# A change to a kernel

A Trainium2 kernel in raw Bass. Each change is traced through the code before it is run; then its result is given, and at the end why.

## The inputs

From the reference program:

~~~python
kernel_name = 'mk_prb_d1_jaxref_r8_6170c3'
~~~

The reference program's inputs, by name, type and shape:

~~~text
L0_attn_x: float32 [4, 1024, 128]
L0_attn_w_attn: float32 [128, 2056]
L0_attn_w_proj: float32 [1024, 128]
L0_attn_ln_w: float32 [64]
L0_ffn_ln_g: float32 [128]
L0_ffn_ln_b: float32 [128]
L0_ffn_Wr: float32 [128, 7]
L0_ffn_W1: float32 [7, 128, 512]
L0_ffn_W3: float32 [7, 128, 512]
L0_ffn_W2: float32 [7, 512, 128]
L0_ffn_W1s: float32 [128, 512]
L0_ffn_W3s: float32 [128, 512]
L0_ffn_W2s: float32 [512, 128]
~~~

## The kernel

This version passes the check below. Parts that the changes do not touch are left out, as marked.

~~~python
import math
from contextlib import ExitStack
import numpy as np
import concourse.bass as bass
from concourse import mybir
from concourse.alu_op_type import AluOpType as ALU
B, T, C = 4, 1024, 128
NB = 8
NBLK = B * NB
KVH = 8
HD = 64
NE = 7
# ... lines 13 to 20 left out
C_TOK, C_SEL, NCONST = 2640, 2672, 2736
PAIRS, NA, BATCH, HS = ((0, 1), (2, 3), (6, 7)), 8, 5, 130
# ... lines 23 to 25 left out
ORDER = (0, 2, 1, 3)
STEPS = ((1, 1), (1, 2), (0, 0), (1, 0), (2, 0), (2, 1), (3, 0), (3, 1), (3, 2), (3, 3))
DIAGONAL, LATER = [STEPS.index((w, 0)) for w in range(4)], [k for k, step in enumerate(STEPS) if step[1]]
SEARCHED = DIAGONAL[:1] + LATER
# ... lines 30 to 61 stand in the diff
def spread(rows):
    items = [(at + by * a + then * b, o, kind, a, b) for o, (kind, at, by, then, na, nb) in enumerate(rows)
             for a in range(na) for b in range(nb)]
    return [(kind, a, b) for _, _, kind, a, b in sorted(items)]
class Passed:
    def __init__(self, engine):
        self.engine, self.at = engine, {}
    def wait_ge(self, sem, value):
        if self.at.get(sem.name, 0) < value:
            self.engine.wait_ge(sem, value)
            self.at[sem.name] = value
def pair_of(s):
    p, k = divmod(s, 10)
# ... lines 75 to 77 left out
def valued(s):
    p, k = divmod(s, 10)
# ... lines 80 to 85 left out
def wanted(kind, i, p):
    if kind in ("k", "v", "swapk", "keys"):
        return p % 2 == 0 and p > 0
    if kind in ("wp", "ss", "scales", "roots", "spread", "tops", "rows"):
# ... lines 90 to 95 stand in the diff
        return p > 0
    if kind in ("decay", "select"):
        return p > 0 or i > 1
    return True
# ... lines 100 to 102 left out
    for kind, ticks in more:
        items += [(T0 + at, len(table), kind, c, 0) for c, at in enumerate(ticks)]
    return [(t, kind, p, i) for t, _, kind, p, i in sorted(items)]
def job_of(kind, p, i):
    if kind in ("k", "v", "swapk", "keys", "wp", "ss", "scales", "roots", "spread", "tops", "rows"):
        return kind, p // 2, i
    if kind in ("xe", "up", "down", "weights", "combine"):
        return kind, EXPERT_PAIRS.index(p), i
    return kind, p, i
PE_JOBS = [(t, job_of(kind, p, i)) for t, kind, p, i in agenda(PE_AT)]
FIRST = [(kind, 0, a) for kind, a, b in spread(PE_FIRST) if kind in ("q", "k", "v")]
FLIPS = ("xe", "ss")
# ... lines 115 to 118 left out
    bank, before, last = {}, {}, {}
# ... lines 120 to 123 left out
    for n, (job, banks) in enumerate(order):
# ... lines 125 to 129 left out
        before[job] = [(last.get(b), b) for b in banks]
# ... lines 131 to 134 left out
def block_program(nc, x, w_qkv, w_gate, wvT, w_proj, ln_w2, ln_g, ln_b, wr, w1, w3, w2, w1s, w3s, w2s, const,
# ... lines 136 to 139 left out
    v, s, te, g, sy = nc.vector, nc.scalar, nc.tensor, nc.gpsimd, nc.sync
# ... lines 141 to 144 left out
    H_d = nc.dram_tensor("H_d", (B * KVH * NB, 128), f32, kind="Internal").ap()
    ctx = ExitStack()
    with ctx:
# ... lines 148 to 151 left out
        def sems(names):
            return [sem(n) for n in names.split()]
# ... lines 154 to 157 left out
        K_ = sb("consts", NCONST)
        ident, utri, ustr, ones = (K_[:, o:o + 128] for o in (C_ID, C_UT, C_US, C_ONE))
        acc = sb("acc", NBLK * C)
        XT = sb("XT", NBLK * 128)
        W = sb("W", 2048)
        Wp = sb("Wp", 1024)
        GB = sb("GB", 2)
        WR = sb("WR", 16)
# ... lines 166 to 171 left out
        SM = sb("SM", 1024)
        SQ = [sb(f"SQ{i}", 1024) for i in range(2)]
        MR = sb("MR", 256)
# ... lines 175 to 181 stand in the diff
            def take(n):
                a = at[0]
                at[0] += n
                assert at[0] <= NU, at
                return U[:, a:a + n]
            return take
        take = carve(0)
        RAWq, SWPq, RAWk = (take(1024) for _ in range(3))
# ... lines 190 to 205 stand in the diff
        XET, YE = take(384), take(384)
# ... lines 207 to 216 stand in the diff
        GT = [take(2048) for _ in range(2)]
        SIL = [take(512) for _ in range(2)]
        Z0 = GT[1][:, 0:7 * HS].rearrange("p (a c) -> p a c", c=HS)
# ... lines 220 to 230 stand in the diff
        s_g = [sem(f"s_g{i}") for i in range(2)]
        s_rb = [sem(f"s_rb{i}") for i in range(2)]
# ... lines 233 to 251 stand in the diff
            p, k, w, _, i, _ = pair_of(s)
            if i:
                return a_so, 6 * p + sum(n > 0 for _, n in STEPS[:k + 1])
            return (g_dw if w in HEAVY[p] else a_sd), weighed(p, w)
# ... lines 256 to 258 left out
        def read_out(job):
            kind, i = job[0], job[1]
            if kind == "score":
# ... lines 262 to 264 left out
                return (a_sh if w in HEAVY[p] else v_t), weighed(p, w)
            if kind == "q":
                return v_q, 2 * i + job[2] + 1
            if kind == "k":
                return v_k, 2 * i + job[2] + 1
            if kind == "v":
                return a_v, 2 * i + job[2] + 1
            if kind == "ss":
# ... lines 273 to 278 stand in the diff
                n = job[2]
                return (a_esilu, 4 * i + n + 1) if n < 4 else (v_eg, 4 * i + n - 3)
            return a_ye, i + 1
        x_v = x.rearrange("b (k p) c -> b p k c", p=128)
        out_v = out.rearrange("b (k p) c -> b p k c", p=128)
        acc_v = acc[:, :].rearrange("p (b k c) -> p b k c", b=B, k=NB)
        xe_z = xe_d.rearrange("(a p) c -> p a c", p=128)
        ye_z = ye_d.rearrange("(a p) c -> p a c", p=128)
        ye_v = ye_d.rearrange("(b k p) c -> b p k c", b=B, p=128)
# ... lines 288 to 294 stand in the diff
        PRUN = P[5][:, :].rearrange("p (a t) -> p a t", a=2)
        ZT_v = ZT.rearrange("p (b x n) -> p x n b", x=4, n=8)[:, 0]
        RT_v = RT.rearrange("p (b x n) -> p x n b", x=8, n=4)[:, 0]
# ... lines 298 to 307 left out
        def _(eng):
            sp = Passed(eng)
            sy.dma_start(acc_v[:, 0], x_v[0]).then_inc(s_x[0], 16)
            sy.dma_start(K_[:, 0:C_COS], const[:, 0:C_COS]).then_inc(s_c, 16)
            sy.dma_start(WR[:, 0:7], wr).then_inc(s_w, 16)
            sy.dma_start(WR[:, 8:16], w_gate).then_inc(s_w, 16)
            sy.dma_start(GB[:, 0:1], ln_g).then_inc(s_w, 16)
            sy.dma_start(GB[:, 1:2], ln_b).then_inc(s_w, 16)
            sy.dma_start(acc_v[:, 1], x_v[1]).then_inc(s_x[1], 16)
            sy.dma_start(W1S, w1s).then_inc(s_ws, 16)
            sy.dma_start(W3S, w3s).then_inc(s_ws, 16)
            sy.dma_start(W2S.rearrange("p (c n) -> p c n", c=4),
                         w2s.rearrange("(c p) n -> p c n", p=128)).then_inc(s_ws, 16)
            sy.dma_start(acc_v[:, 2], x_v[2]).then_inc(s_x[2], 16)
            sy.dma_start(acc_v[:, 3], x_v[3]).then_inc(s_x[3], 16)
            sy.dma_start(W4[:, :, 0:384], w_qkv).then_inc(s_wp, 16)
            sy.dma_start(wv_.rearrange("p (u n) -> p u n", u=4), wvT).then_inc(s_wp, 16)
# ... lines 325 to 386 left out
            def rows(u):
# ... lines 388 to 393 left out
            def store_roots(u):
                sp.wait_ge(v_rr, u + 1)
# ... lines 396 to 398 left out
                sy.dma_start(R_d[128 * (u % 2):128 * (u % 2) + 128], RR).then_inc(s_rd, 16)
            def spread_roots(u):
                sp.wait_ge(s_rd, 16 * (u + 1))
                sp.wait_ge(p_ss, u + 1)
                for i in range(2):
                    for hd in range(2):
                        sy.dma_start(SQ[i][64 * hd:64 * hd + 64, :].rearrange("p (m q) -> p m q", m=4),
                                     R_v[u % 2, 2 * i + hd].partition_broadcast(64)).then_inc(s_rb[i], 16)
            def place(kind, u, i):
                if kind == "swapq":
                    swap_q(u)
                elif kind == "swapk":
                    swap_k(u)
                elif kind == "keys":
                    copy_keys(u)
                elif kind == "row":
                    load_decay_row(u)
                elif kind == "tops":
                    store_tops(u)
                elif kind == "rows":
                    rows(u)
                elif kind == "roots":
                    store_roots(u)
                elif kind == "spread":
# ... lines 423 to 428 stand in the diff
                    sy.dma_start(YO[:, 1024 * u:1024 * u + 1024].rearrange("p (k c) -> p k c", c=128), ye_v[u]).then_inc(s_yo[u], 16)
# ... lines 430 to 435 stand in the diff
            for _, kind, p, i in agenda(SP_AT, [("load", LOAD_AT), ("store", STORE_AT)]):
                place(*(job_of(kind, p, i) if kind not in ("load", "store") else (kind, p, 0)))
            sp.wait_ge(s_z, 48)
            sp.wait_ge(s_hd, 32)
            sp.wait_ge(s_zy, 64)
            sp.wait_ge(s_ye, 48 * NE)
            sp.wait_ge(s_out, 16 * 8)
            sp.wait_ge(s_sc, 16 * 64)
            sp.wait_ge(s_k, 32 * 16)
            sp.wait_ge(s_rd, 16 * 16)
            sp.wait_ge(s_md, 16 * 16)
# ... lines 447 to 450 left out
        def _(eng):
            pe = Passed(eng)
            def bank_of(job):
                for last, b in BEFORE[job]:
# ... lines 455 to 462 stand in the diff
            def flip(to, src):
                return te.transpose(to, src, ident)
            def product(to, weights, moving, start=True, stop=True):
                for lo in (0, 64):
                    mm = te.matmul(to[lo:lo + 64], weights[:, lo:lo + 64], moving, start=start, stop=stop)
                return mm
            def setup(kind, a, b):
                if kind == "xt":
                    pe.wait_ge(s_c, 16)
                    pe.wait_ge(v_xc, a + 1)
                    pe.wait_ge(a_xt, 2 * a + b)
                    for q in range(4):
                        o = 512 * b + 128 * q
                        tr = te.transpose(P[6][:, 128 * q:128 * q + 128], XC[a % 2][:, o:o + 128], ident)
                    tr.then_inc(p_xt, 1)
                elif kind == "gate":
                    pe.wait_ge(s_w, 64)
                    pe.wait_ge(a_xt, 2 * a + b + 1)
                    for k in range(NB * a + 4 * b, NB * a + 4 * b + 4):
                        mm = te.matmul(P[5][:, 8 * k:8 * k + 8], XT[:, 128 * k:128 * k + 128], WR[:, 8:16],
                                       start=True, stop=True)
                    if b == 1:
                        mm.then_inc(p_gate, 1)
                elif kind == "ht":
# ... lines 487 to 491 left out
                    for q in range(4):
                        tr = te.transpose(P[7][:, 128 * q:128 * q + 128], hn_v[:, NB * a + 4 * b + q, 0:128], ident)
                    tr.then_inc(p_ht, 1)
                elif kind == "rt":
                    pe.wait_ge(a_ht, 2 * a + b + 1)
# ... lines 497 to 503 stand in the diff
                elif kind == "up":
                    i, par = 4 * a + b, b % 2
                    pe.wait_ge(a_ht, a + 1)
                    pe.wait_ge(s_ws, 48)
                    pe.wait_ge(a_silu, i - 1)
                    te.matmul(P[2 * par][:, :], W1S[:, 128 * b:128 * b + 128], hT[:, 512 * a:512 * a + 512],
                              start=True, stop=True).then_inc(p_ca, 1)
                    pe.wait_ge(v_gt, i - 1)
                    te.matmul(P[2 * par + 1][:, :], W3S[:, 128 * b:128 * b + 128], hT[:, 512 * a:512 * a + 512],
                              start=True, stop=True).then_inc(p_cb, 1)
                elif kind == "down":
                    pe.wait_ge(v_add, a)
                    for q in range(2 * b, 2 * b + 2):
                        for f in range(4):
                            pe.wait_ge(v_gt, 4 * a + f + 1)
                            mm = te.matmul(P[4][:, 128 * q:128 * q + 128],
                                           GT[a % 2][:, 512 * f + 128 * q:512 * f + 128 * q + 128],
                                           W2S[:, 128 * f:128 * f + 128], start=f == 0, stop=f == 3)
                    if b == 1:
                        mm.then_inc(p_sd, 1)
                elif kind == "wv":
                    pe.wait_ge(s_wp, 96)
                    for hh in range(2):
# ... lines 527 to 531 left out
                        for u in range(4):
                            mm = te.matmul(P[6 + hh][:, 64 * u:64 * u + 64], wv_[half, 128 * u:128 * u + 128],
                                           K_[half, C_H:C_H + 64], start=True, stop=True)
                        mm.then_inc(p_wv, 1)
                elif kind == "wpe":
# ... lines 537 to 540 left out
                    for hh in range(2):
                        mm = te.matmul(P[6 + a][64 * hh:64 * hh + 64, :], HLm[half, :], wp_v[half, hh],
# ... lines 543 to 563 left out
            def side(job):
                kind = job[0]
                if kind in ("q", "k"):
# ... lines 567 to 569 left out
                    pb = bank_of(job)
                    pe.wait_ge(s_wp, 96)
                    pe.wait_ge(a_xt, 2 * b + 2)
                    mm = product(pb[:, :], W[:, w:w + 128], XT[:, o:o + 512], start=True, stop=True)
                    mm.then_inc(p_q if kind == "q" else p_k, 1)
                elif kind == "v":
                    u, half = job[1:]
                    b, w = u // 4, 512 * (u % 4) + 384
                    pb = bank_of(job)
                    pe.wait_ge(a_xt, 2 * b + 2)
                    pe.wait_ge(a_wv, 2)
                    for q in range(4):
                        o = 1024 * b + 512 * half + 128 * q
                        mm = product(pb[:, 128 * q:128 * q + 128], XT[:, o:o + 128], W[:, w:w + 128], start=True, stop=True)
                    mm.then_inc(p_v, 1)
                elif kind == "ss":
                    u = job[1]
                    pb = bank_of(job)
                    pe.wait_ge(a_sq, 2 * u + 2)
                    pe.wait_ge(s_ct, 16)
                    for i in range(2):
                        for m in range(4):
                            mm = te.matmul(pb[32 * m:32 * m + 32, 0:256], K_[:, C_SEL + 32 * i:C_SEL + 32 * i + 32],
                                           SQ[i][:, 256 * m:256 * m + 256], start=i == 0, stop=i == 1)
                    mm.then_inc(p_ss, 1)
                elif kind == "wp":
                    u, half = job[1:]
                    h = 2 * u % 8
                    pb = bank_of(job)
                    pe.wait_ge(g_n, 2 * u + 2)
                    for q in range(4):
                        o = 512 * half + 128 * q
                        for pp in range(2):
# ... lines 603 to 608 stand in the diff
                    pe.wait_ge(s_xe, 16 * (e + 1))
                    for q in range(3):
                        tr = flip(pb[:, 128 * q:128 * q + 128], XE[e % 2][:, HS * q:HS * q + 128])
                    tr.then_inc(p_xe, 1)
                elif kind == "up":
                    e, n = job[1:]
                    w, f = n // 4, n % 4
                    pb = bank_of(job)
                    pe.wait_ge(a_xet, e + 1)
                    pe.wait_ge(s_ew, 48 * (e + 1))
                    product(pb[:, 0:384], EW[w][:, 128 * f:128 * f + 128], XET, start=True, stop=True).then_inc(p_up, 1)
                else:
                    e = job[1]
                    pb = bank_of(job)
                    for q in range(3):
                        for f in range(4):
                            pe.wait_ge(v_eg, 4 * e + f + 1)
                            mm = product(pb[:, 128 * q:128 * q + 128], GTe[:, 384 * f + 128 * q:384 * f + 128 * q + 128],
                                           EW[2][:, 128 * f:128 * f + 128], start=f == 0, stop=f == 3)
                    mm.then_inc(p_dn, 1)
            def scores(s):
                p, k, w, m, i, blocks = pair_of(s)
                u, ki = p // 2, p % 2
                pe.wait_ge(g_q, 2 * p + m // 2 + 1)
                pe.wait_ge(s_k, 32 * (u + 1))
                bank_of(("score", s))
                first = BANK["score", s]
                for n, j in enumerate(blocks):
                    for hd in range(2):
                        bank = P[first + hd]
                        rows = slice(64 * hd, 64 * hd + 64)
                        lo = 128 if i == 0 and n == 1 else 0
                        mm = te.matmul(bank[:, 256 * n:256 * n + 256 - lo],
                                       Kt[u % 2][(ki + hd) % 2][rows, 128 * j:128 * j + 128],
                                       Qt[p % 2][m // 2][rows, 256 * (m % 2) + lo:256 * (m % 2) + 256],
                                       start=True, stop=True)
                        if n == 1:
                            mm.then_inc(p_s, 1)
            def values(at):
                s = at - at % 10 + TAKEN[at % 10]
                p, k, w, m, i, blocks = pair_of(s)
                un, u, hu = 4 * p + w, p // 2, p % 2
                c = 256 * (w % 2)
                turns = taken_of(w, False)
# ... lines 653 to 659 stand in the diff
                    pe.wait_ge(a_v, 2 * u + m // 2 + 1)
                else:
                    pe.wait_ge(a_v, 2 * u + (2 * m - 1) // 4 + 1)
                pe.wait_ge(*squared(s))
                for n, j in enumerate(blocks):
                    for hd in range(2):
# ... lines 666 to 668 left out
                        mm = te.matmul(P[4][64 * hd:64 * hd + 64, c + lo:c + 256], vt, A[s % NA][:, o:o + 256 - lo],
                                       start=begins and n == 0, stop=ends and n == 1)
                mm.then_inc(p_av, 1)
            for kind, a, b in spread(PE_FIRST):
# ... lines 673 to 682 left out
        def _(eng):
            ac = Passed(eng)
            ac.wait_ge(s_w, 64)
            def setup(kind, a, b):
                o = 1024 * a + 512 * b
                if kind == "xt":
                    ac.wait_ge(p_xt, 2 * a + b + 1)
# ... lines 690 to 696 stand in the diff
                    ac.wait_ge(p_ca, i + 1)
                    ac.wait_ge(v_gt, i - 1)
                    s.activation(SIL[i % 2], P[2 * (i % 2)][:, :], ACT.Silu).then_inc(a_silu, 1)
# ... lines 700 to 707 left out
                elif kind == "wp":
# ... lines 709 to 713 left out
                elif kind == "es":
                    ac.wait_ge(v_esd, 1)
                    s.activation(ES[:, :], ES[:, :], ACT.Exp, scale=0.5).then_inc(a_es, 1)
# ... lines 717 to 721 left out
            def decays(p, w):
                un, m = 4 * p + w, ORDER[w]
                b, h = p // 8, p % 8
# ... lines 725 to 732 stand in the diff
                    ac.wait_ge(g_dw if wb in HEAVY[pb] else v_t, weighed(pb, wb))
                for k2 in range(2):
                    n = NB * KVH * b + KVH * (2 * m + k2) + h
                    lo, hi = (0, 256) if k2 == 0 else (256, 384)
                    ex = s.activation(D[un % 3][:, lo:hi], HR[:, 256 * m + 128 * k2:256 * m + 256], ACT.Exp,
                                      scale=1.0 if w in HEAVY[p] else 0.5,
                                      bias=(negH if w in HEAVY[p] else negG)[:, n:n + 1])
                ex.then_inc(a_d, 1)
            def side(job):
                kind = job[0]
                if kind == "q":
                    p, half = job[1:]
                    ac.wait_ge(p_q, 2 * p + half + 1)
                    ac.wait_ge(s_sq, 64 * p)
                    s.activation(RAWq[:, 512 * half:512 * half + 512], P[BANK[job]][:, :], ACT.Copy).then_inc(a_rq, 1)
                elif kind == "k":
                    u, half = job[1:]
                    ac.wait_ge(p_k, 2 * u + half + 1)
                    ac.wait_ge(s_sk, 64 * u)
                    s.activation(RAWk[:, 512 * half:512 * half + 512], P[BANK[job]][:, :], ACT.Copy).then_inc(a_rk, 1)
                elif kind == "v":
                    u, half = job[1:]
                    vt = Vt[u % 2].rearrange("p (k d) -> p k d", d=64)[:, 8 * half:8 * half + 8]
                    ac.wait_ge(p_v, 2 * u + half + 1)
                    ac.wait_ge(v_one, 2)
                    if u > 1:
# ... lines 759 to 764 stand in the diff
                    ac.wait_ge(p_up, 8 * e)
                    s.activation(XET, P[BANK[job]][:, 0:384], ACT.Identity, scale=GB[:, 0:1],
                                 bias=GB[:, 1:2]).then_inc(a_xet, 1)
                elif kind == "up" and job[2] < 4:
                    e, f = job[1:]
                    ac.wait_ge(p_up, 8 * e + f + 1)
                    ac.wait_ge(p_dn, e)
                    s.activation(GTe[:, 384 * f:384 * f + 384], P[BANK[job]][:, 0:384], ACT.Silu).then_inc(a_esilu, 1)
                elif kind == "down":
                    e = job[1]
                    ac.wait_ge(p_dn, e + 1)
                    ac.wait_ge(s_ye, 48 * e)
                    for q in range(3):
                        gate = XE[e % 2][:, HS * q + 129:HS * q + 130]
                        ye = s.activation(YE[:, 128 * q:128 * q + 128], P[BANK[job]][:, 128 * q:128 * q + 128], ACT.Copy,
                                          scale=gate)
                    ye.then_inc(a_ye, 1)
            def free(s):
                if s >= NA:
                    ac.wait_ge(v_mx, searched(s - NA))
                    ac.wait_ge(p_av, valued(s - NA))
            def square(n):
# ... lines 787 to 789 left out
                if i == 0:
                    a_ = A[n % NA].rearrange("p (a t) -> p a t", a=2)[:, :, 0:384]
                    if w in HEAVY[p]:
                        free(n)
                        first = 512 * BANK["score", n]
# ... lines 795 to 800 left out
                else:
# ... lines 802 to 804 left out
                    for t, j in enumerate(blocks):
                        c = ES_AT[m] + 16 * m * (p // 8) + KVH * j + p % 8
                        sq = s.activation(A[n % NA].rearrange("p (a n t) -> p n a t", a=2, n=2)[:, t],
# ... lines 808 to 837 left out
        def _(eng):
# ... lines 839 to 1106 left out
            def setup(kind, a, b):
# ... lines 1108 to 1113 left out
                elif kind == "gate":
                    i = 4 * a + b
                    ve.wait_ge(a_silu, i + 1)
                    ve.wait_ge(p_cb, i + 1)
                    if a == 1:
                        ve.wait_ge(s_z, 48)
                    ve.wait_ge(p_sd, a - 1)
                    v.tensor_tensor(GT[a % 2][:, 512 * b:512 * b + 512], SIL[i % 2], P[2 * (i % 2) + 1][:, :],
                                    ALU.mult).then_inc(v_gt, 1)
                elif kind == "add":
                    o = 512 * a
                    ve.wait_ge(p_sd, a + 1)
                    v.tensor_tensor(acc[:, o:o + 512], P[4][:, :], acc[:, o:o + 512], ALU.add).then_inc(v_add, 1)
                elif kind == "hl":
                    ve.wait_ge(s_wp, 96)
                    ve.wait_ge(s_c, 16)
# ... lines 1130 to 1136 left out
                    side((kind, 0, a))
            def side(job):
                kind = job[0]
                if kind == "wp":
# ... lines 1141 to 1150 stand in the diff
                    ve.wait_ge(p_up, 8 * e + f + 5)
                    ve.wait_ge(a_esilu, 4 * e + f + 1)
                    v.tensor_tensor(gt, gt, P[BANK[job]][:, 0:384], ALU.mult).then_inc(v_eg, 1)
                elif kind == "q":
                    p, half = job[1:]
                    ve.wait_ge(a_rq, 2 * p + half + 1)
                    ve.wait_ge(s_ct, 16)
                    if p > 1:
                        ve.wait_ge(p_s, 20 * (p - 2) + (20 if half else 12))
                    v.tensor_tensor(Qt[p % 2][half][:, :], P[BANK[job]][:, :], cosT[:, 512 * half:512 * half + 512],
                                    ALU.mult).then_inc(v_q, 1)
                else:
                    u, half = job[1:]
                    cols = slice(512 * half, 512 * half + 512)
                    ve.wait_ge(a_rk, 2 * u + half + 1)
                    ve.wait_ge(s_ct, 16)
                    if u > 1:
                        ve.wait_ge(p_s, 40 * (u - 1))
                    v.tensor_tensor(Kt[u % 2][0][:, cols], P[BANK[job]][:, :], cosT[:, cols], ALU.mult).then_inc(v_k, 1)
            def diagonal(s):
# ... lines 1171 to 1175 left out
                if s >= NA:
                    ve.wait_ge(p_av, valued(s - NA))
                    ve.wait_ge(v_mx, searched(s - NA))
                first = 512 * BANK["score", s]
                ve.wait_ge(p_s, 2 * s + 2)
                v.scalar_tensor_tensor(A[s % NA].rearrange("p (a t) -> p a t", a=2)[:, :, 0:384],
                                       PS[:, first:first + 1024].rearrange("p (a t) -> p a t", a=2)[:, :, 0:384],
                                       8.0 * GUARD, bc(D[un % 3], 1, 2), ALU.add, ALU.mult).then_inc(v_t, 1)
            def maximum(s):
# ... lines 1185 to 1193 left out
                if i == m:
                    ve.wait_ge(v_red, un)
                if m == 0:
                    a4 = A[s % NA].rearrange("p (a n t) -> p a n t", a=2, n=4)
                    v.tensor_tensor(RUN.rearrange("p (a n t) -> p a n t", a=2, n=2), a4[:, :, 0:2], a4[:, :, 0:3:2],
                                    ALU.max).then_inc(v_mx, 1)
                    fold(un)
# ... lines 1201 to 1207 stand in the diff
                    v.tensor_tensor(PRUN[:, :, 128:256], PRUN[:, :, 128:256], diag[:, :, 1, 0:128], ALU.max).then_inc(v_mx, 1)
                    done += 2
                for n in range(1 if i == 1 else 0, 2):
                    ve.wait_ge(v_mx, done)
                    v.tensor_tensor(run if i == m and n == 1 else PRUN, a_[:, :, n], PRUN, ALU.max).then_inc(v_mx, 1)
# ... lines 1213 to 1215 left out
            def fold(un):
                p, w = divmod(un, 4)
                u, c = p // 2, 16 * (un % 16)
                if u > 1:
                    ve.wait_ge(s_md, 16 * (u - 1))
                ve.wait_ge(v_mx, 16 * p + MAXOPS[w + 1])
                v.tensor_reduce(MR[:, c:c + 16], RUN.rearrange("p (b r) -> p b r", r=32), AX, ALU.max,
                                apply_transpose=True).then_inc(v_red, 1)
            def scales(u, part):
                at = 14 * u + 1
                if part == 0:
                    ve.wait_ge(s_g[u % 2], 64 * (u // 2 + 1))
                    v.tensor_reduce(M_.rearrange("p (a c) -> p a c", a=2),
                                    MF[:, 128 * (u % 2):128 * (u % 2) + 128].rearrange("p (a j c) -> p a c j", a=2, j=4), AX,
                                    ALU.max).then_inc(v_m, 1)
                    if u == 0:
                        v.memset(RT, 0.0).then_inc(v_f, 1)
                    ve.wait_ge(p_ss, u + 1)
                    v.transpose(ZT, P[BANK["ss", u, 0]][:, 0:256]).then_inc(v_tz, 1)
                    ve.wait_ge(v_tz, u + 1)
                    v.tensor_scalar(ys_v.bitcast(i32), ZT_v.bitcast(i32), -0.5, 1597463007.0, ALU.mult, ALU.add).then_inc(v_f, 1)
                    ve.wait_ge(v_f, at + 1)
                    v.tensor_tensor(ts, ys, ys, ALU.mult).then_inc(v_f, 1)
                    ve.wait_ge(v_f, at + 2)
                    v.scalar_tensor_tensor(ts_v, ts_v, -0.5, ZT_v, ALU.mult, ALU.mult).then_inc(v_f, 1)
                    ve.wait_ge(v_f, at + 3)
                    v.scalar_tensor_tensor(ys, ts, 1.5, ys, ALU.add, ALU.mult).then_inc(v_f, 1)
                elif part == 1:
                    ve.wait_ge(v_f, at + 4)
                    v.tensor_tensor(dens_v, ys_v[:, 4:8], ZT_v[:, 4:8], ALU.mult).then_inc(v_f, 1)
                    ve.wait_ge(v_f, at + 5)
                    ve.wait_ge(v_m, u + 1)
                    v.scalar_tensor_tensor(dens, M_, 0.5e-6, dens, ALU.mult, ALU.add).then_inc(v_f, 1)
                    ve.wait_ge(v_f, at + 6)
                    v.scalar_tensor_tensor(dens, dens, 2e-15, M_, ALU.mult, ALU.mult).then_inc(v_f, 1)
                    ve.wait_ge(v_f, at + 7)
                    v.tensor_tensor(zs_v, dens_v, ZT_v[:, 0:4], ALU.add).then_inc(v_f, 1)
                else:
                    y, y_v, t, t_v = ys[:, 0:32], ys_v[:, 0:4], ts[:, 0:32], ts_v[:, 0:4]
                    for n in range(2):
                        ve.wait_ge(v_f, at + 8 + 3 * n)
                        v.tensor_tensor(t, y, y, ALU.mult).then_inc(v_f, 1)
                        ve.wait_ge(v_f, at + 9 + 3 * n)
                        v.scalar_tensor_tensor(t, t, -0.5, zs, ALU.mult, ALU.mult).then_inc(v_f, 1)
                        ve.wait_ge(v_f, at + 10 + 3 * n)
                        if n == 0:
                            v.scalar_tensor_tensor(y, t, 1.5, y, ALU.add, ALU.mult).then_inc(v_f, 1)
                        else:
                            v.scalar_tensor_tensor(RT_v, t_v, 1.5, y_v, ALU.add, ALU.mult).then_inc(v_f, 1)
                    ve.wait_ge(v_f, at + 14)
                    ve.wait_ge(s_rd, 16 * u)
# ... lines 1267 to 1273 stand in the diff
                if kind == "scale":
                    diagonal(10 * p + DIAGONAL[i])
                elif kind == "top":
                    maximum(10 * p + SEARCHED[i])
                elif kind == "scales":
                    scales(p // 2, i)
                elif kind == "gates":
                    ve.wait_ge(v_gk, 1)
                    ve.wait_ge(s_sc, 16 * 32)
                    v.tensor_copy(hn_v[:, :, 129], gk[:, :]).then_inc(v_gk, 1)
                elif kind == "add":
# ... lines 1285 to 1296 stand in the diff
            def normalise(b):
                _, (_, _, _, _, rs2) = norm_small(b)
                po.wait_ge(v_xc, b + 1)
# ... lines 1300 to 1304 left out
            def rotate(job):
# ... lines 1306 to 1308 left out
                po.wait_ge(s_ct, 16)
                if kind == "q":
                    to, sw, made, added, cosine = Qt[u % 2][half][:, :], SWPq[:, cols], g_mq, g_q, v_q
                    po.wait_ge(s_sq, 64 * (u + 1))
                else:
                    to, sw, made, added, cosine = Kt[u % 2][0][:, cols], SWPk[:, cols], g_mk, g_k, v_k
                    po.wait_ge(s_sk, 64 * (u + 1))
# ... lines 1316 to 1318 left out
                g.tensor_tensor(to, to, sw, ALU.add).then_inc(added, 1)
            def weigh(p, w):
                n = 10 * p + DIAGONAL[w]
                a_ = A[n % NA].rearrange("p (a t) -> p a t", a=2)[:, :, 0:384]
                po.wait_ge(a_sh, weighed(p, w))
# ... lines 1324 to 1434 left out
~~~

## The check

Each version is built for the chip and then run in the instruction-level simulator with its race detector on. The run must end, and the outputs must be finite and agree with the reference within bounds. A version can fail by a data race, a semaphore race, a deadlock, NaN or inf, wrong values, a read of memory that it has not written, or a refusal by the build. The simulator fills memory that was never written with NaN and refuses most reads of bytes that still belong to an earlier tile.

## Change 1, to the kernel above

~~~diff
--- before.py
+++ after.py
@@ -30,32 +30,34 @@
 TAKEN = (2, 0, 1, 3, 4, 5, 7, 8, 9, 6)
 ES_AT = (0, 0, 64, 192)
 MAXOPS = (0, 1, 6, 9, 16)
+NTAIL = 2
+NSH = 8 - NTAIL
 HEAVY = [(3,)] * 9 + [(1, 3)] * 23
 EXPERT_PAIRS, EARLY = (11, 14, 17, 20, 23, 26, 29), 6
 PE_FIRST = [("xt", 22, 28.59, 4.36, 4, 2), ("gate", 31.08, 28, 0.97, 4, 2), ("ht", 32.16, 28.14, 5.08, 4, 2),
-            ("rt", 41.4, 27.8, 1.12, 4, 2), ("up", 33.04, 24.16, 6.2, 8, 4), ("down", 66.9, 24.8, 6.12, 8, 2),
+            ("rt", 41.4, 27.8, 1.12, 4, 2), ("up", 33.04, 24.16, 6.2, NSH, 4), ("down", 66.9, 24.8, 6.12, NSH, 2),
             ("wv", 134.1, 0, 0, 1, 1), ("wpe", 138.72, 1, 0, 2, 1), ("cs", 132.53, 0, 0, 1, 1),
             ("hc", 144.93, 0, 0, 1, 1), ("tt", 155.59, 0, 0, 1, 1), ("cn", 162.68, 0, 0, 1, 1),
             ("k", 147.14, 4.08, 0, 2, 1), ("q", 167.45, 4, 0, 2, 1), ("v", 159.28, 4.43, 0, 2, 1)]
-ACT_FIRST = [("xt", 22.31, 28.84, 4.68, 4, 2), ("ht", 37.33, 28.36, 3.36, 4, 2), ("silu", 39.95, 23.79, 6.11, 8, 4),
+ACT_FIRST = [("xt", 22.31, 28.84, 4.68, 4, 2), ("ht", 37.33, 28.36, 3.36, 4, 2), ("silu", 39.95, 23.79, 6.11, NSH, 4),
              ("wv", 130.05, 0, 0, 1, 1), ("wp", 143.43, 1.04, 0, 2, 1), ("ex", 117.57, 0, 0, 1, 1),
              ("hs", 149.37, 0, 0, 1, 1), ("es", 169, 0, 0, 1, 1), ("e1", 172.32, 0, 0, 1, 1),
              ("k", 151.74, 4.33, 0, 2, 1), ("q", 190.18, 4, 0, 2, 1), ("v", 163.14, 3.92, 0, 2, 1)]
-DVE_FIRST = [("norm", 4.77, 29.15, 0.82, 4, 30), ("gate", 39.97, 24.16, 6.28, 8, 4), ("add", 83.46, 24.04, 0, 8, 1),
+DVE_FIRST = [("norm", 4.77, 29.15, 0.82, 4, 30), ("gate", 39.97, 24.16, 6.28, NSH, 4), ("add", 83.46, 24.04, 0, NSH, 1),
              ("hl", 110.14, 0, 0, 1, 1), ("one", 132.74, 0, 0, 1, 1), ("forget", 117.51, 0.77, 0, 36, 1), ("forget", 173.9, 0.5, 0, 2, 1),
              ("logits", 128.9, 0, 0, 1, 1), ("route", 149.17, 0.64, 0, 52, 1), ("k", 153.48, 3.98, 0, 2, 1),
              ("q", 187.97, 4.31, 0, 2, 1)]
 POOL_FIRST = [("norm", 38.88, 32.76, 0, 3, 1), ("scatter", 170.28, 4.09, 0, EARLY, 1),
               ("select", 294.1, 6.18, 0, 2, 1), ("k", 159.29, 8.22, 0, 2, 1),
               ("q", 232.63, 8.35, 0, 2, 1)]
-PE_AT = [(37.72, 'ss', 0), (67.72, 'wp', 0), (68.61, 'wp', 1), (2.88, 'xe', 0), (10.38, 'up', 0), (10.98, 'up', 1), (19.08, 'up', 2), (32.45, 'up', 3), (33.97, 'up', 4), (38.85, 'up', 5), (45.84, 'up', 6), (45.85, 'up', 7), (53.18, 'down', 0), (-25.42, 'k', 0), (-20.62, 'k', 1), (-19.97, 'q', 0), (-16.69, 'q', 1), (-13.67, 'v', 0), (5.29, 'v', 1)]
-ACT_AT = [(15.27, 'nt', 0), (27.7, 'nt', 1), (-1.8, 'decay', 0), (-0.92, 'decay', 1), (0.43, 'decay', 2), (10.28, 'decay', 3), (35.85, 'sq', 0), (28.66, 'sq', 1), (10.61, 'xe', 0), (21.13, 'up', 0), (23.78, 'up', 1), (25.45, 'up', 2), (45.43, 'up', 3), (62.53, 'down', 0), (-21.92, 'k', 0), (-20.49, 'k', 1), (-10.98, 'q', 0), (-10.23, 'q', 1), (-7.23, 'v', 0), (9.88, 'v', 1), (6.96, 'square', 0), (7.5, 'square', 1), (14.68, 'square', 2), (15.16, 'square', 3), (15.26, 'square', 4), (15.77, 'square', 5), (7.99, 'weigh', 0), (8.07, 'weigh', 1), (13.69, 'weigh', 2), (14.95, 'weigh', 3)]
-DVE_AT = [(29.51, 'scales', 0), (31.4, 'scales', 1), (36.84, 'scales', 2), (63.26, 'wp', 0), (63.3, 'wp', 1), (30.1, 'up', 4), (30.39, 'up', 5), (43.42, 'up', 6), (43.45, 'up', 7), (-27.66, 'k', 0), (-27.53, 'k', 1), (-16.89, 'q', 0), (-16.71, 'q', 1), (-7.07, 'scale', 0), (-5.98, 'scale', 1), (0.98, 'scale', 2), (2.91, 'scale', 3), (2.27, 'top', 0), (4.08, 'top', 1), (4.93, 'top', 2), (5.56, 'top', 3), (7.87, 'top', 4), (12.43, 'top', 5), (12.68, 'top', 6)]
+PE_AT = [(20.50, "sup", 0), (20.60, "sup", 1), (20.70, "sup", 2), (20.80, "sup", 3), (20.90, "sup", 4), (21.00, "sup", 5), (21.10, "sup", 6), (21.20, "sup", 7), (30.30, "sup", 8), (30.40, "sup", 9), (30.50, "sup", 10), (30.60, "sup", 11), (30.70, "sup", 12), (30.80, "sup", 13), (30.90, "sup", 14), (31.00, "sup", 15), (29.0, "sdn", 0), (40.0, "sdn", 1), (37.72, 'ss', 0), (67.72, 'wp', 0), (68.61, 'wp', 1), (2.88, 'xe', 0), (10.38, 'up', 0), (10.98, 'up', 1), (19.08, 'up', 2), (32.45, 'up', 3), (33.97, 'up', 4), (38.85, 'up', 5), (45.84, 'up', 6), (45.85, 'up', 7), (53.18, 'down', 0), (-25.42, 'k', 0), (-20.62, 'k', 1), (-19.97, 'q', 0), (-16.69, 'q', 1), (-13.67, 'v', 0), (5.29, 'v', 1)]
+ACT_AT = [(24.70, "sup", 0), (24.80, "sup", 1), (24.90, "sup", 2), (25.00, "sup", 3), (34.10, "sup", 4), (34.20, "sup", 5), (34.30, "sup", 6), (34.40, "sup", 7), (15.27, 'nt', 0), (27.7, 'nt', 1), (-1.8, 'decay', 0), (-0.92, 'decay', 1), (0.43, 'decay', 2), (10.28, 'decay', 3), (35.85, 'sq', 0), (28.66, 'sq', 1), (10.61, 'xe', 0), (21.13, 'up', 0), (23.78, 'up', 1), (25.45, 'up', 2), (45.43, 'up', 3), (62.53, 'down', 0), (-21.92, 'k', 0), (-20.49, 'k', 1), (-10.98, 'q', 0), (-10.23, 'q', 1), (-7.23, 'v', 0), (9.88, 'v', 1), (6.96, 'square', 0), (7.5, 'square', 1), (14.68, 'square', 2), (15.16, 'square', 3), (15.26, 'square', 4), (15.77, 'square', 5), (7.99, 'weigh', 0), (8.07, 'weigh', 1), (13.69, 'weigh', 2), (14.95, 'weigh', 3)]
+DVE_AT = [(21.00, "sup", 0), (21.10, "sup", 1), (21.20, "sup", 2), (21.30, "sup", 3), (34.40, "sup", 4), (34.50, "sup", 5), (34.60, "sup", 6), (34.70, "sup", 7), (33.9, "sdn", 0), (41.0, "sdn", 1), (29.51, 'scales', 0), (31.4, 'scales', 1), (36.84, 'scales', 2), (63.26, 'wp', 0), (63.3, 'wp', 1), (30.1, 'up', 4), (30.39, 'up', 5), (43.42, 'up', 6), (43.45, 'up', 7), (-27.66, 'k', 0), (-27.53, 'k', 1), (-16.89, 'q', 0), (-16.71, 'q', 1), (-7.07, 'scale', 0), (-5.98, 'scale', 1), (0.98, 'scale', 2), (2.91, 'scale', 3), (2.27, 'top', 0), (4.08, 'top', 1), (4.93, 'top', 2), (5.56, 'top', 3), (7.87, 'top', 4), (12.43, 'top', 5), (12.68, 'top', 6)]
 POOL_AT = [(53.03, 'combine', 0), (76.29, 'combine', 1), (84.1, 'combine', 2), (-9.73, 'select', 0), (-9.23, 'select', 1), (-9.12, 'select', 2), (5.57, 'select', 3), (0.72, 'heavy', 0), (4.98, 'heavy', 1), (5.64, 'heavy', 2), (9.49, 'heavy', 3), (69.16, 'norm', 0), (55.0, 'norm', 1), (-21.65, 'k', 0), (-13.19, 'k', 1), (-12.54, 'q', 0), (-10.24, 'q', 1)]
 SCATTER_AT = [18 * c / 5 for c in range(64 - EARLY)]
 GATES_AT = [SCATTER_AT[32 - EARLY] - 1]
 SP_FIRST = [("row", 0), ("swapk", 0), ("swapq", 0), ("keys", 0)]
-SP_AT = [(26.0, 'tops', 0), (33.34, 'rows', 0), (-26.51, 'swapk', 0), (-25.12, 'swapq', 0), (-21.73, 'keys', 0), (-21.74, 'row', 0), (-10.42, 'weights', 0), (-6.32, 'weights', 1), (34.86, 'roots', 0), (36.65, 'spread', 0)]
+SP_AT = [(2.0, "sload", 0), (26.0, 'tops', 0), (33.34, 'rows', 0), (-26.51, 'swapk', 0), (-25.12, 'swapq', 0), (-21.73, 'keys', 0), (-21.74, 'row', 0), (-10.42, 'weights', 0), (-6.32, 'weights', 1), (34.86, 'roots', 0), (36.65, 'spread', 0)]
 LOAD_AT = [20 * EXPERT_PAIRS[-1] + 76 + b for b in range(B)]
 ADD_AT = [LOAD_AT[c // 2] + 14 + c % 2 for c in range(2 * B)]
 STORE_AT = [max(ADD_AT[2 * b + 1], 20 * (8 * b + 7) + 64) + 6 for b in range(B)]
@@ -90,6 +92,8 @@
         return p % 2 == 1
     if kind in ("sq", "norm"):
         return p % 2 == i
+    if kind in ("sload", "sup", "sdn"):
+        return p == 31
     if kind in ("xe", "up", "down", "weights", "combine"):
         return p in EXPERT_PAIRS
     if kind in ("q", "swapq", "row"):
@@ -175,7 +179,7 @@
         Kt = [[sb(f"Kt{u}{i}", 1024) for i in range(2)] for u in range(2)]
         Qt = [[sb(f"Qt{i}{half}", 512) for half in range(2)] for i in range(2)]
         AX_ = sb("AX", 1024 * (NA - 6))
-        NU = 25920
+        NU = 26176
         U = sb("U", NU)
         def carve(first):
             at = [first]
@@ -190,16 +194,16 @@
         take = carve(3072)
         MORE = [take(1024) for _ in range(2)] + [AX_[:, 1024 * i:1024 * i + 1024] for i in range(NA - 6)]
         SWPk = take(1024)
-        take = carve(6912)
+        take = carve(7168)
         Vt = [take(1024) for _ in range(2)]
         A = [take(1024) for _ in range(4)] + MORE
         RUN = take(512)
         D = [take(384) for _ in range(3)]
         Y = [take(1024) for _ in range(4)]
         ZT, RT, RR, MF = (take(256) for _ in range(4))
-        take = carve(20224)
+        take = carve(20480)
         HR = take(1024)
-        EXPERTS = 21248
+        EXPERTS = 21504
         take = carve(EXPERTS)
         EW = [take(512) for _ in range(3)]
         XE = [take(3 * HS) for _ in range(2)]
@@ -207,10 +211,14 @@
         GTe = take(1536)
         YO = U[:, EXPERTS:EXPERTS + 4096]
         HL = sb("HL", 1)
+        HX = [U[:, 6144 + 512 * i:6656 + 512 * i] for i in range(NTAIL)]
+        TW = [U[:, 512 * i:512 * i + 512] for i in range(3)]
+        TG = [[RAWk[:, 0:512], RAWk[:, 512:1024], SWPk[:, 0:512], SWPk[:, 512:1024]],
+              [Kt[0][i][:, 512 * j:512 * j + 512] for i in range(2) for j in range(2)]]
         take = carve(3072)
         RW_ = take(2048)
         wpr = take(1024)
-        take = carve(6912)
+        take = carve(7168)
         XC = [take(1024) for _ in range(2)]
         hT = take(4096)
         W1S, W3S, W2S = take(512), take(512), take(512)
@@ -220,11 +228,13 @@
         take = carve(EXPERTS)
         hn = take(NBLK * HS)
         wv_ = take(512)
+        def hidden(half):
+            return HX[half - NSH] if half >= NSH else hT[:, 512 * half:512 * half + 512]
         hn_v = hn.rearrange("p (k c) -> p k c", c=HS)
         PS = ctx.enter_context(nc.psum_tensor("PS", [128, 4096], f32))
         P = [PS[:, 512 * i:512 * i + 512] for i in range(8)]
-        s_c, s_ct, s_w, s_hd, s_z, s_zy, s_sc, s_ye, s_out, s_wp, s_ws, s_ew, s_xe, s_hr, s_rd, s_md = sems(
-            "s_c s_ct s_w s_hd s_z s_zy s_sc s_ye s_out s_wp s_ws s_ew s_xe s_hr s_rd s_md")
+        s_c, s_ct, s_w, s_hd, s_z, s_zy, s_sc, s_ye, s_out, s_wp, s_ws, s_ew, s_xe, s_hr, s_rd, s_md, s_tw = sems(
+            "s_c s_ct s_w s_hd s_z s_zy s_sc s_ye s_out s_wp s_ws s_ew s_xe s_hr s_rd s_md s_tw")
         s_x = [sem(f"s_x{i}") for i in range(4)]
         s_k = sem("s_k")
         s_sq, s_sk = sem("s_sq"), sem("s_sk")
@@ -233,19 +243,19 @@
         s_yo = [sem(f"s_yo{i}") for i in range(B)]
         p_xt, p_gate, p_ht, p_rt, p_ca, p_cb, p_sd, p_wv, p_wpe, p_cs, p_hc, p_tt, p_cn = sems(
             "p_xt p_gate p_ht p_rt p_ca p_cb p_sd p_wv p_wpe p_cs p_hc p_tt p_cn")
-        p_s, p_av, p_q, p_k, p_v, p_ss, p_wp, p_xe, p_up, p_dn = sems(
-            "p_s p_av p_q p_k p_v p_ss p_wp p_xe p_up p_dn")
+        p_s, p_av, p_q, p_k, p_v, p_ss, p_wp, p_xe, p_up, p_dn, p_su, p_sn = sems(
+            "p_s p_av p_q p_k p_v p_ss p_wp p_xe p_up p_dn p_su p_sn")
         a_xt, a_ht, a_silu, a_wv, a_wp, a_ex, a_hs, a_es, a_e1 = sems(
             "a_xt a_ht a_silu a_wv a_wp a_ex a_hs a_es a_e1")
-        a_so, a_sd, a_sh, a_rq, a_rk, a_v, a_d, a_nt, a_sq, a_xet, a_esilu, a_ye = sems(
-            "a_so a_sd a_sh a_rq a_rk a_v a_d a_nt a_sq a_xet a_esilu a_ye")
+        a_so, a_sd, a_sh, a_rq, a_rk, a_v, a_d, a_nt, a_sq, a_xet, a_esilu, a_ye, a_su = sems(
+            "a_so a_sd a_sh a_rq a_rk a_v a_d a_nt a_sq a_xet a_esilu a_ye a_su")
         v_z, v_st, v_ag, v_rs, v_xc, v_hn, v_gt, v_add, v_hl, v_one = sems(
             "v_z v_st v_ag v_rs v_xc v_hn v_gt v_add v_hl v_one")
         v_ch, v_lg, v_na, v_z1, v_pre, v_lG, v_hc, v_ng, v_esd, v_es = sems(
             "v_ch v_lg v_na v_z1 v_pre v_lG v_hc v_ng v_esd v_es")
         v_ro, v_oh, v_tot, v_cnt, v_is, v_e1, v_gk = sems("v_ro v_oh v_tot v_cnt v_is v_e1 v_gk")
-        v_t, v_mx, v_red, v_q, v_k, v_m, v_tz, v_f, v_rr, v_wp, v_cmb, v_eg = sems(
-            "v_t v_mx v_red v_q v_k v_m v_tz v_f v_rr v_wp v_cmb v_eg")
+        v_t, v_mx, v_red, v_q, v_k, v_m, v_tz, v_f, v_rr, v_wp, v_cmb, v_eg, v_su = sems(
+            "v_t v_mx v_red v_q v_k v_m v_tz v_f v_rr v_wp v_cmb v_eg v_su")
         g_hn, g_mq, g_q, g_mk, g_k, g_sel, g_n, g_dw = sems("g_hn g_mq g_q g_mk g_k g_sel g_n g_dw")
         BANK, BEFORE = bank_plan()
         def squared(s):
@@ -273,6 +283,11 @@
                 return v_tz, i + 1
             if kind == "wp":
                 return v_wp, 2 * i + job[2] + 1
+            if kind == "sup":
+                n = job[2]
+                return (a_su, n // 2 + 1) if n % 2 == 0 else (v_su, n // 2 + 1)
+            if kind == "sdn":
+                return v_add, NSH + job[2] + 1
             if kind == "xe":
                 return a_xet, i + 1
             if kind == "up":
@@ -288,7 +303,7 @@
         xe_v = xe_d.rearrange("(e a p) c -> e p a c", e=NE, p=128)
         RW = RW_.rearrange("p (a n) -> p a n", a=4)
         W4 = W[:, :].rearrange("p (u n) -> p u n", u=4)
-        CHOICE = U[:, 19712:20224]
+        CHOICE = U[:, 19968:20480]
         HLm = SM[:, 448:512]
         Hs, Hc = RW[:, 3, 0:256], RW[:, 2, 0:256]
         cosT, sinT = K_[:, C_COS:C_COS + 1024], K_[:, C_SIN:C_SIN + 1024]
@@ -423,6 +438,13 @@
                     spread_roots(u)
                 elif kind == "weights":
                     load_expert(u, i == 0)
+                elif kind == "sload":
+                    sp.wait_ge(s_sq, 64 * 32)
+                    sp.wait_ge(g_q, 64)
+                    sy.dma_start(TW[0], w1s).then_inc(s_tw, 16)
+                    sy.dma_start(TW[1], w3s).then_inc(s_tw, 16)
+                    sy.dma_start(TW[2].rearrange("p (c n) -> p c n", c=4),
+                                 w2s.rearrange("(c p) n -> p c n", p=128)).then_inc(s_tw, 16)
                 elif kind == "load":
                     sp.wait_ge(s_ye, 48 * NE)
                     sp.wait_ge(p_dn, NE)
@@ -430,6 +452,8 @@
                 else:
                     sp.wait_ge(v_wp, 8 * u + 8)
                     sp.wait_ge(v_cmb, 2 * u + 2)
+                    if u == B - 1:
+                        sp.wait_ge(v_add, 8)
                     store_out(u)
             for kind, i in SP_FIRST:
                 place(kind, 0, i)
@@ -455,8 +479,8 @@
                     if last is not None:
                         pe.wait_ge(*read_out(last))
                     elif b < 4:
-                        pe.wait_ge(a_silu, 32)
-                        pe.wait_ge(v_gt, 32)
+                        pe.wait_ge(a_silu, 4 * NSH)
+                        pe.wait_ge(v_gt, 4 * NSH)
                     else:
                         pe.wait_ge(a_wp, b - 5)
                 return P[BANK[job]]
@@ -497,7 +521,7 @@
                     if a == B - 1:
                         pe.wait_ge(v_ch, 1)
                     for k in range(NB * a + 4 * b, NB * a + 4 * b + 4):
-                        mm = te.matmul(P[5][:, 256 + 8 * k:256 + 8 * k + 7], hT[:, 128 * k:128 * k + 128],
+                        mm = te.matmul(P[5][:, 256 + 8 * k:256 + 8 * k + 7], hidden(k // 4)[:, 128 * (k % 4):128 * (k % 4) + 128],
                                        WR[:, 0:7], start=True, stop=True)
                     if b == 1:
                         mm.then_inc(p_rt, 1)
@@ -603,6 +627,21 @@
                             mm = product(pb[:, 128 * q:128 * q + 128], Y[(2 * u + pp) % 4][:, o:o + 128],
                                            Wp[:, 128 * (h + pp):128 * (h + pp) + 128], start=pp == 0, stop=pp == 1)
                     mm.then_inc(p_wp, 1)
+                elif kind == "sup":
+                    c, n = divmod(job[2], 8)
+                    f, w = divmod(n, 2)
+                    pb = bank_of(job)
+                    pe.wait_ge(s_tw, 48)
+                    te.matmul(pb[:, :], TW[w][:, 128 * f:128 * f + 128], HX[c], start=True, stop=True).then_inc(p_su, 1)
+                elif kind == "sdn":
+                    c = job[2]
+                    pb = bank_of(job)
+                    for q in range(4):
+                        for f in range(4):
+                            pe.wait_ge(v_su, 4 * c + f + 1)
+                            mm = te.matmul(pb[:, 128 * q:128 * q + 128], TG[c][f][:, 128 * q:128 * q + 128],
+                                           TW[2][:, 128 * f:128 * f + 128], start=f == 0, stop=f == 3)
+                    mm.then_inc(p_sn, 1)
                 elif kind == "xe":
                     e = job[1]
                     pb = bank_of(job)
@@ -653,7 +692,7 @@
                 begins, ends = at % 10 == turns[0], at % 10 == turns[-1]
                 if at % 10 in (0, 4):
                     if at == 0:
-                        pe.wait_ge(v_add, 8)
+                        pe.wait_ge(v_add, NSH)
                     else:
                         pe.wait_ge(a_nt, 2 * p + w // 2)
                 if i == 0:
@@ -690,7 +729,7 @@
                     s.activation(XT[:, o:o + 512], P[6][:, :], ACT.Copy).then_inc(a_xt, 1)
                 elif kind == "ht":
                     ac.wait_ge(p_ht, 2 * a + b + 1)
-                    s.activation(hT[:, o:o + 512], P[7][:, :], ACT.Identity, scale=GB[:, 0:1],
+                    s.activation(hidden(2 * a + b), P[7][:, :], ACT.Identity, scale=GB[:, 0:1],
                                  bias=GB[:, 1:2]).then_inc(a_ht, 1)
                 elif kind == "silu":
                     i = 4 * a + b
@@ -725,8 +764,8 @@
                 ac.wait_ge(s_hr, 16 * (p + 1))
                 ac.wait_ge(v_ng, 2)
                 if un < 3:
-                    ac.wait_ge(p_sd, 8)
-                    ac.wait_ge(p_cb, 32)
+                    ac.wait_ge(p_sd, NSH)
+                    ac.wait_ge(p_cb, 4 * NSH)
                     ac.wait_ge(p_rt, 4)
                 else:
                     pb, wb = divmod(un - 3, 4)
@@ -759,6 +798,13 @@
                         ac.wait_ge(p_av, 20 * (u - 1))
                     s.activation(vt[:, :, 0:63], P[BANK[job]][:, :].rearrange("p (k d) -> p k d", d=64)[:, :, 0:63],
                                  ACT.Copy).then_inc(a_v, 1)
+                elif kind == "sup":
+                    c, f = divmod(job[2], 4)
+                    ac.wait_ge(p_su, 8 * c + 2 * f + 1)
+                    ac.wait_ge(g_k, 32)
+                    ac.wait_ge(s_sk, 64 * 16)
+                    ac.wait_ge(p_s, 600)
+                    s.activation(TG[c][f], P[BANK["sup", 31, 8 * c + 2 * f]][:, :], ACT.Silu).then_inc(a_su, 1)
                 elif kind == "xe":
                     e = job[1]
                     ac.wait_ge(p_xe, e + 1)
@@ -1141,10 +1187,23 @@
                     u, half = job[1:]
                     o = 1024 * (u // 4) + 512 * half
                     ve.wait_ge(p_wp, 2 * u + half + 1)
-                    ve.wait_ge(v_add, 8)
+                    ve.wait_ge(v_add, NSH + downs)
                     ve.wait_ge(v_wp, 2 * u + half)
                     ve.wait_ge(v_cmb, added)
                     v.tensor_tensor(acc[:, o:o + 512], P[BANK[job]][:, :], acc[:, o:o + 512], ALU.add).then_inc(v_wp, 1)
+                elif kind == "sup":
+                    c, f = divmod(job[2], 4)
+                    ve.wait_ge(p_su, 8 * c + 2 * f + 2)
+                    ve.wait_ge(a_su, 4 * c + f + 1)
+                    v.tensor_tensor(TG[c][f], TG[c][f], P[BANK["sup", 31, 8 * c + 2 * f + 1]][:, :], ALU.mult).then_inc(v_su, 1)
+                elif kind == "sdn":
+                    c = job[2]
+                    o = 512 * (NSH + c)
+                    ve.wait_ge(p_sn, c + 1)
+                    ve.wait_ge(v_add, NSH + c)
+                    ve.wait_ge(v_wp, projected)
+                    ve.wait_ge(v_cmb, added)
+                    v.tensor_tensor(acc[:, o:o + 512], P[BANK[job]][:, :], acc[:, o:o + 512], ALU.add).then_inc(v_add, 1)
                 elif kind == "up" and job[2] >= 4:
                     e, f = job[1], job[2] - 4
                     gt = GTe[:, 384 * f:384 * f + 384]
@@ -1201,7 +1260,7 @@
                     return
                 done = 16 * p + MAXOPS[w] + (0 if i == 1 else 2 * i - 1)
                 if i == 1:
-                    ve.wait_ge(v_add, 8)
+                    ve.wait_ge(v_add, NSH)
                     ve.wait_ge(v_mx, done)
                     v.tensor_tensor(PRUN, a_[:, :, 0], diag[:, :, 0], ALU.max).then_inc(v_mx, 1)
                     ve.wait_ge(v_mx, done + 1)
@@ -1267,7 +1326,7 @@
                     v.transpose(RR, RT).then_inc(v_rr, 1)
             norming = [norms(b) for b in range(B)]
             forgetting, routing = forget(), route()
-            added = projected = 0
+            added = projected = downs = 0
             for kind, a, b in spread(DVE_FIRST):
                 setup(kind, a, b)
             for t, kind, p, i in agenda(DVE_AT, [("gates", GATES_AT), ("add", ADD_AT)]):
@@ -1285,12 +1344,14 @@
                     a_ = acc[:, 512 * p:512 * p + 512]
                     ve.wait_ge(s_yo[p // 2], 16)
                     ve.wait_ge(v_cmb, p)
+                    ve.wait_ge(v_add, NSH + downs)
                     ve.wait_ge(v_wp, projected)
                     v.tensor_tensor(a_, a_, YO[:, 512 * p:512 * p + 512], ALU.add).then_inc(v_cmb, 1)
                     added += 1
                 else:
                     side(job_of(kind, p, i))
                     projected += kind == "wp"
+                    downs += kind == "sdn"
         @block.gpsimd
         def _(eng):
             po = Passed(eng)
~~~

### Trace

1. The diff, in order.
- `NTAIL = 2`, `NSH = 6`: the first-phase lists for `up`, `down`, `silu`, `gate` and `add` shrink from 8 halves to 6.
- PE/ACT/DVE/SP agendas gain `sup`, `sdn` and `sload`; `wanted` restricts them to p = 31.
- `NU` becomes 26176; carves move 6912→7168, 20224→20480 and 21248→21504; `CHOICE` moves by 256.
- New views: `HX` in U[6144:7168], `TW` in U[0:1536], `TG` over RAWk, SWPk and Kt[0]; function `hidden`.
- New semaphores `s_tw p_su p_sn a_su v_su`; `read_out` gains `sup` and `sdn`.
- SP gains three weight loads, and the last store waits `v_add` 8.
- Counts of 8 and 32 become `NSH` and `4 * NSH`; `rt` reads and `ht` writes go through `hidden`.
- PE, ACT and DVE gain side bodies; `downs` enters the `v_add` waits.

2. Space in U.
Setup: XC 7168–9216, hT –13312, three weights –14848, GT –18944, SIL –19968, then CHOICE 19968–20480, HR –21504, hn 4160 and wv_ 512 end at 26176. This equals `NU`.
Steady: Vt –9216, A –13312, RUN –13824, D –14976, Y –19072, four small tiles –20096. Experts: 1536+780+768+1536 ends at 26124.
Printed tensors total 51715 words, 206860 bytes, against about 208 KiB usable by the Trainium skill (SBUF). Lines 166 to 171 are left out, so the total cannot be formed; growth is 1 KiB.

3. Does HX survive? SWPk and `wpr` end at 6144, and Vt and XC start at 7168. `ht` for a = 3, b = 0, 1 writes HX[0] and HX[1]; `rt` reads `hidden(k // 4)`, and k = 24..31 gives halves 6 and 7. No printed tile covers that range.

4. Can TW be overwritten, or written too early? It covers RAWq and half of SWPq. `sp.wait_ge(s_sq, 64 * 32)` follows all swaps out of RAWq; `sp.wait_ge(g_q, 64)` follows the last Pool add from SWPq (2 per p, 32 pairs). PE waits `s_tw` 48, the full count for three DMAs, so partial completions cannot meet it. Closed.

5. Is TG free? RAWk and SWPk: `s_sk` 1024 and `g_k` 32 are both final. Kt[0] is last used by u = 14, pairs 28 and 29, whose scores end at `p_s` 600. The keys copy for it precedes those scores through `s_k`. ACT waits all of them, and DVE follows through `a_su`. Closed.

6. Semaphore counts of `sup`. PE n = 0: c 0, f 0, w 0, `p_su` 1; n = 9: c 1, f 0, w 1, `p_su` 10; n = 15 gives 16. ACT index 4 waits 8+0+1 = 9, and DVE index 4 waits 10 and `a_su` 5. Read-outs for n = 8 and n = 9 are `a_su` 5 and `v_su` 5. Matmuls write fp32 512 columns, one bank; DVE has one PSUM input. `sdn` 0 waits `v_su` 4, `sdn` 1 waits 8. Values and counts agree.

7. `v_add`: six setup adds, then `sdn` makes 7 and 8. The DVE `sdn` waits 6 and 7 before them, `wp` waits `NSH + downs`, and the final store waits 8. These are consistent.

8. Does queue order let the tail progress? Agenda ticks are 20p + at. For p = 31, base 620:
- PE: sup 0–7 at 640.5–641.2; wp of p = 29 at 647.72 and 648.61; sdn 0 at 649.0; sup 8–15 at 650.3–651.0; ss at 657.72; sdn 1 at 660.
- ACT: sup 0–3 at 644.7–645.0; sq at 648.66; sup 4–7 at 654.1–654.4.
- DVE: sup 0–3 at 641.0–641.3; wp of p = 29 at 643.26; scales 0 at 649.51; scales 1 at 651.4; sdn 0 at 653.9; sup 4–7 at 654.4–654.7; scales 2 at 656.84.

9. First batch: can PE sup 0–7 pass? Their banks are released by ACT sup 0–3 and DVE sup 0–3. ACT before 644.7 includes the p = 29 `down`, which needs PE at 633.18, already issued. DVE needs only `p_su` and `a_su`. Then DVE waits in wp for PE at 647.72; the banks there are released by work at or before 645.0. It moves.

10. Second batch. DVE reaches `scales(15, 0)` and meets `ve.wait_ge(p_ss, u + 1)`, that is 16. Only PE's `ss` of p = 31 raises it, and by the ticks that stands behind sdn 0 and sup 8–15 on PE. DVE is strict FIFO by the Trainium skill (PSUM), and PE matmuls stay in program order, so neither can step past.
While DVE stands there, sdn 0 (`v_add` 7) and sup 9, 11, 13, 15 (`v_su` 5–8) cannot be read out, since their DVE readers are at 653.9 and later. ACT can release only sup 8, 10, 12, 14.

11. How many banks are there? P[4] is the value accumulator and P[5] is `PRUN`; `PAIRS` names (0,1), (2,3), (6,7), six banks. By the ticks, PE must place sdn 0, eight sups and ss, ten jobs, before DVE moves. Five of them stay held by DVE. It works only if the plan stacks sup 8, 10, 12, 14 and ss all on the one remaining bank.
In tick order, a rotation or oldest-first choice takes six distinct banks for sdn 0 and sup 8–12, and sup 13 then returns to sdn 0's bank and waits `v_add` 7. With only two side banks it stops at sup 9 or 10. The body of `bank_plan` is left out, so the exact job is not printed.

12. Could another wait order save it? `pe.wait_ge(*read_out(last))` stands on PE before each job, so in tick order the `ss` matmuls are not issued. In tick order, the cycle is PE sup → `v_add` 7 or `v_su` 5 → DVE after scales 0 → `p_ss` 16 → PE ss behind sup.
Did the passing code have this shape? At p = 31 nothing stood between the p = 29 wp and ss on PE, so ss followed directly. The new block creates the dependency.

13. Weighing: data placement, weight loads and counts hold. The forecast fault is the tail cycle of step 12; it depends on the unseen bank choice, but almost every choice among six banks closes it. It would stop the run before any output comparison. A lesser risk is the unseen SBUF total.

Verdict before the run: it deadlocks (chance of passing: 25 in 100).

### Result

The version passed the check.

## Why change 1 passed

A near version failed with a data race:

~~~text
RaceCondition: Single-core race (core 0)
WRITE(U) without proper synchronization with prior op WRITE(U) which is DVE instruction #288, but this WRITE is only synchronized with DVE instructions through #272. The current op is SDMA packets on HWDGE queue of SP (qSPDynamicHW) engines 0,1,2,3,4,5,6,7,8,9,10,11,12,13,14,15 (#28 on engine 0).
Prior Instruction I-8768 : DVE Memset wait:S[v_lg]>=1 out=[dt.float32@U_set+19968:[[26176, 128], [1, 512]]] mode=Const constant=0  update:S[v_ch]++1
[cut]
~~~

From that version to this one:

~~~diff
--- before.py
+++ after.py
@@ -202,5 +202,5 @@
         Y = [take(1024) for _ in range(4)]
         ZT, RT, RR, MF = (take(256) for _ in range(4))
-        take = carve(20224)
+        take = carve(20480)
         HR = take(1024)
         EXPERTS = 21504
~~~

The easiest place to break is the moved layout of `U`. `CHOICE = U[:, 19968:20480]` is scratch of the first phase, cleared by the DVE Memset in the message (offset 19968, 512 columns, raising `v_ch`). Behind it stands `HR`, which a DMA fills. In the passing version `take = carve(20480)` starts `HR` exactly where `CHOICE` ends, and `EXPERTS = 21504` is where `HR` ends.

The near version differs only in `carve(20224)`. There `HR` covers 20224 to 21248 and shares columns 20224 to 20480 with `CHOICE`. The message names an SP-queue DMA write to `U` ordered only through DVE instruction 272, while the Memset is 288. It gives no address for the DMA, but only the start of `HR` differs between the two versions, so the write is one into `HR`. With no wait added, the shift by 256 of `CHOICE` thus required the same shift of `HR`; disjoint columns, not an added wait, keep the pair apart.

The rule, from the message, is that two writes to the same bytes need an ordering. The passing layout needs none. The other new risks close too: `HX` at 6144 to 7168 lies between `wpr`/`SWPk` and `Vt`/`XC`, and `TW` waits for the final `s_sq` and `g_q` counts.

On a chip. No chip run of this version is shown, and a pass in the simulator leaves that open.

The trace in hindsight. Steps 10, 11, 12 and 13 went wrong. Step 10 is right that DVE stands at `ve.wait_ge(p_ss, u + 1)` ahead of `sdn` 0 and `sup` 4 to 7, but it took the ticks for PE's queue order: `jobs_of` puts the `FLIPS` jobs, `ss` among them, first in each batch, so PE issues `ss` ahead of `sup` 8 to 15. A hang also needs one of the jobs up to `ss` to reuse a bank whose last reader is a later DVE job. Even in tick order, step 11 itself found an assignment that does not: DVE-read jobs hold five banks, and `sup` 8, 10, 12, 14 and `ss` reuse the sixth. But its "only if" is false: a job that ACT reads may also come first on a bank that a DVE-read job takes afterwards, for example `sup` 8 then 9 on one bank, 10 then 11, 12 then 13, and 14 then 15 on three more, with `sdn` 0 and `ss` on the last two. Step 12 then stated the cycle as fact, and step 13 assumed without checking that "almost every choice" closes it. The queue dependency of `ss` on `sup` 0 to 7 and `sdn` 0 is real; the closed cycle was not shown.

The printed `read_out` gives even `sup` jobs to `a_su` and ACT, whose queue does not stand behind that DVE wait. That showed the cycle was conditional, so it could not carry the forecast. The pass shows that this build's order completes, not how many other orders would.

Step 2's sums are correct and contain the deciding boundary, `CHOICE` to 20480 and `HR` from there, but step 13 never named it as the riskiest access.

To carry over. When a change shifts hand-carved regions of one buffer, recompute every start and end, including views given by literal columns such as `CHOICE`, for all phases whose accesses have no ordering between them. Treat a bank-reuse cycle as proven only when each reused bank and its reader are known.
